# A change to a kernel

A Trainium2 kernel in raw Bass. Each change is traced through the code before it is run; then its result is given, and at the end why.

## The inputs

From the reference program:

~~~python
kernel_name = 'mk_adaln_ffn_d2_seqx_r8_380e8b'
~~~

The reference program's inputs, by name, type and shape:

~~~text
x: float32 [128, 32, 512]
cond_128: float32 [128, 128]
fside_S_0: float32 [32]
L0_cond_W0: float32 [128, 128]
L0_cond_b0: float32 [128]
L0_cond_W1: float32 [128, 128]
L0_cond_b1: float32 [128]
L0_cond_W2: float32 [128, 8]
L0_cond_b2: float32 [8]
L0_cond_weight: float32 [8, 32, 32, 1]
L0_cond_bias_k: float32 [8, 32]
L0_ffn_W_base: float32 [512, 512]
L0_ffn_b_base: float32 [512]
L0_ffn_lora_A: float32 [16, 8, 512]
L0_ffn_lora_B: float32 [16, 512, 8]
L0_ffn_router_W: float32 [16, 512]
L0_ffn_router_b: float32 [16]
L0_ffn_domain_prior: float32 [16]
L0_ffn_active: int32 [4]
L1_cond_weight: float32 [32, 8, 9]
L1_cond_c_weight: float32 [32, 128]
L1_ffn_base_W: float32 [512, 512]
L1_ffn_gate_W: float32 [28, 512]
L1_ffn_lora_A: float32 [28, 8, 512]
L1_ffn_lora_B: float32 [28, 512, 8]
~~~

## The kernel

This version passes the check below. Parts that the changes do not touch are left out, as marked.

~~~python
import numpy as np
import concourse.bass as bass
from concourse import mybir
from contextlib import ExitStack
P = 128
BATCH, CH, D = 128, 32, 512
BT = P // CH
NT = BATCH // BT
HC = D // P
NPH, NQ = 4, D // 4
GROUPS, GC, TAPS = 4, 8, 9
CG = BT * GROUPS
WIN = 12
KIM = WIN * GC
NQP = NQ + 2
E0, ACT0, R = 16, 4, 8
L0N = ACT0 * R
ZS = R + 1
Z0N = ACT0 * ZS
E1 = 28
L1N = E1 * R
H1N = L1N + E1
HB = L1N // 2
K1 = HB + 1
K0 = 3 * L0N + 5
MK = 8
UA = 3
# ... lines 28 to 30 left out
UNROLL, LAG = 4, 2
C_COND, C_W0, C_W1, C_W2, C_B2, C_B0, C_B1, C_FS, C_CW = 0, 128, 256, 384, 392, 400, 401, 402, 403
C_END = C_CW + CH
class Tile:
    def __init__(self, i, c):
        self.i, self.c = i, c
    def __add__(self, n):
        return Tile(self.i, self.c + n)
    def n(self):
        return self.c if self.i is None else self.i * UNROLL + self.c
    def mod(self, m):
        return self.c % m
    def over(self, m):
        return self.c // m if self.i is None else self.i * (UNROLL // m) + self.c // m
    def count(self, of=1, part=1):
        return self.c * of + part if self.i is None else self.i * (UNROLL * of) + (self.c * of + part)
    def live(self):
        return self.i is not None or 0 <= self.c < NT
# ... lines 49 to 56 left out
def build(nc, x, xt, pack, kw, rows_a, rows_b, router, active, b_base, w0, w1, a1, b1, wc, out):
# ... lines 58 to 62 left out
    with ctx:
        def sb(name, shape, dt=f32):
            return ctx.enter_context(nc.sbuf_tensor(name, shape, dt))
        def pb(name, banks=1):
            return ctx.enter_context(nc.psum_tensor(name, [P, banks * 512], f32))
        def sem(name):
            return ctx.enter_context(nc.semaphore(name))
        scratch = nc.dram_tensor("x1_scratch", (NT, P, NPH, NQP), f32, kind="Internal").ap()
        pack_sb = sb("pack_sb", [P, C_END])
# ... lines 72 to 78 stand in the diff
        a1_sb = sb("a1_sb", [P, HC, H1N])
        wc_sb = sb("wc_sb", [KIM, GROUPS, NPH * GC])
        w0_hi = sb("w0_hi", [P, HC, Z0N + D], f32r)
        w0_lo = sb("w0_lo", [P, HC, Z0N + D], f32r)
        w1_hi = sb("w1_hi", [P, HC, D], f32r)
        w1_lo = sb("w1_lo", [P, HC, D], f32r)
        a1_hi = sb("a1_hi", [P, HC, H1N], f32r)
        a1_lo = sb("a1_lo", [P, HC, H1N], f32r)
        b0_round = sb("b0_round", [K0, D], f32r)
        b0_stack = sb("b0_stack", [K0, D], f32r)
        b1_hi = sb("b1_hi", [K1, 2, D], f32r)
        b1_lo = sb("b1_lo", [K1, 2, D], f32r)
        mix = sb("mix", [P, NT, P])
        ident = sb("ident", [P, P])
        ident_r = sb("ident_r", [P, P], f32r)
        ones = sb("ones", [P, P])
        ones_r = sb("ones_r", [P, P], f32r)
        a0 = sb("a0", [P, HC, Z0N])
        minus_lo_row = sb("minus_lo_row", [P, 1])
        iota_e_i = sb("iota_e_i", [P, E1], i32)
        iota_e = sb("iota_e", [P, E1])
        m1 = sb("m1", [P, BATCH])
        m2 = sb("m2", [P, BATCH])
# ... lines 102 to 106 left out
        att = sb("att", [P, MK])
        att_t = sb("att_t", [MK, BATCH])
        beta0 = sb("beta0", [P, NT])
# ... lines 110 to 119 stand in the diff
        x_sb = sb("x_sb", [P, 4, D])
        xt_sb = sb("xt_sb", [P, 4, HC * P])
        xt_hi = sb("xt_hi", [P, 2, HC * P], f32r)
        xt_lo = sb("xt_lo", [P, 2, HC * P], f32r)
# ... lines 124 to 152 left out
        gate = sb("gate", [P, E1])
        g1 = sb("g1", [P, 2, K1])
# ... lines 155 to 163 stand in the diff
        ZA, ZB, ZE = 512 - Z0N - NY, 512, 512 + NY
        HALVES = {"a": (slice(ZA, ZB), slice(0, Z0N + NY)), "b": (slice(ZB, ZE), slice(Z0N + NY, Z0N + D))}
        p_z0 = p_y0[:, ZA:ZA + Z0N]
        p_x1 = p_y0[:, ZA + Z0N:ZE]
        ld_pack, ld_kw, ld_rows_a, ld_rows_b, ld_rt = sem("ld_pack"), sem("ld_kw"), sem("ld_rows_a"), sem("ld_rows_b"), sem("ld_rt")
        ld_act, ld_w1 = sem("ld_act"), sem("ld_w1")
        ld_w0 = [sem(f"ld_w0_{c}") for c in range(HC)]
        ld_a1, ld_b1, ld_wc = sem("ld_a1"), sem("ld_b1"), sem("ld_wc")
        x_loaded = [sem(f"x_loaded{n}") for n in range(4)]
        xt_loaded = [sem(f"xt_loaded{n}") for n in range(4)]
# ... lines 174 to 176 left out
        zeroed_id, ident_done, ones_done = sem("zeroed_id"), sem("ident_done"), sem("ones_done")
        iotas_done, mix_zeroed, x1_padded = sem("iotas_done"), sem("mix_zeroed"), sem("x1_padded")
        g1_padded, lomask_0, lomask_1, lomask_2, lomask_done = sem("g1_padded"), sem("lomask_0"), sem("lomask_1"), sem("lomask_2"), sem("lomask_done")
        u1_mm, m1_done = sem("u1_mm"), sem("m1_done")
        u2_mm, m2_done = sem("u2_mm"), sem("m2_done")
        am_mm, am_done, am_max_done, am_exp_done = sem("am_mm"), sem("am_done"), sem("am_max_done"), sem("am_exp_done")
        am_rec_done, att_done, att_t_mm, att_t_done = sem("am_rec_done"), sem("att_done"), sem("att_t_mm"), sem("att_t_done")
        beta1_mm, beta1_done, beta0_mm, beta0_done = sem("beta1_mm"), sem("beta1_done"), sem("beta0_mm"), sem("beta0_done")
        mix_mm, mix_act_done, mix_dve_done = sem("mix_mm"), sem("mix_act_done"), sem("mix_dve_done")
        iota_e_done, a0_done, a0_hi_done, a0_lo_done = sem("iota_e_done"), sem("a0_done"), sem("a0_hi_done"), sem("a0_lo_done")
        ident_r_done = sem("ident_r_done")
        ones_r_done, w0_hi_dve, rsw0_mm, rsw0_done = sem("ones_r_done"), sem("w0_hi_dve"), sem("rsw0_mm"), sem("rsw0_done")
        w0_hi_act, w0_lo_done = sem("w0_hi_act"), sem("w0_lo_done")
        w1_hi_done, w1_lo_done = sem("w1_hi_done"), sem("w1_lo_done")
        a1_hi_done, a1_lo_done = sem("a1_hi_done"), sem("a1_lo_done")
        b0_round_done, b0_done = sem("b0_round_done"), sem("b0_done")
        rsw1_mm, rsw1_done, b1_hi_done, b1_lo_done = sem("rsw1_mm"), sem("rsw1_done"), sem("b1_hi_done"), sem("b1_lo_done")
        zrow_mm, rs0_done, vlog_done, vall_done = sem("zrow_mm"), sem("rs0_done"), sem("vlog_done"), sem("vall_done")
        vrow_done, z_mul_done, z_add_done = sem("vrow_done"), sem("z_mul_done"), sem("z_add_done")
        rs1_mm, rs1_done = sem("rs1_mm"), sem("rs1_done")
        beta5_ones, beta5_hi, beta5_lo, beta5_done = sem("beta5_ones"), sem("beta5_hi"), sem("beta5_lo"), sem("beta5_done")
# ... lines 198 to 204 stand in the diff
        g0_lo_done, g0_beta_done = sem("g0_lo_done"), sem("g0_beta_done")
        g0_tr, g0t_done, y0_mm, x1_done = sem("g0_tr"), sem("g0t_done"), sem("y0_mm"), sem("x1_done")
# ... lines 207 to 212 left out
        x_v = x.rearrange("(t b) c h -> t (b c) h", b=BT)
# ... lines 214 to 216 left out
        def is_last(tile):
            return tile.i is None and tile.c == NT - 1
# ... lines 219 to 225 stand in the diff
                eng.wait_ge(semaphore, t.count(of, part))
        def after_dma(eng, semaphores, tile, ahead=0, count=16):
            t = tile + ahead
# ... lines 229 to 237 stand in the diff
            return a.rearrange("p r (a o) -> p a r o", o=GC)
# ... lines 239 to 278 stand in the diff
            sp.dma_start(b1_sb[0:1], b1_v[0:1]).then_inc(ld_b1, 16)
            sp.dma_start(b1_sb[1:K1], b1_v[1:K1]).then_inc(ld_b1, 16)
            def step(s):
                if (s + -1).live():
# ... lines 283 to 306 left out
        def _(pool):
# ... lines 308 to 314 left out
            pool.memset(minus_lo_row[2 * L0N:3 * L0N], -1.0).then_inc(lomask_1, 1)
            pool.wait_ge(lomask_1, 1)
            pool.affine_select(out=minus_lo_row[:], in_=minus_lo_row[:], compare_op=ALU.not_equal, fill=-1.0,
                               base=-(3 * L0N + 2), pattern=[[0, 1]], channel_multiplier=1).then_inc(lomask_2, 1)
            pool.wait_ge(lomask_2, 1)
            pool.affine_select(out=minus_lo_row[:], in_=minus_lo_row[:], compare_op=ALU.not_equal, fill=-1.0,
                               base=-(3 * L0N + 4), pattern=[[0, 1]], channel_multiplier=1).then_inc(lomask_done, 1)
# ... lines 322 to 328 stand in the diff
            pool.wait_ge(ld_rows_a, 16)
            for k in range(ACT0):
                pool.tensor_copy(a0[:, :, k * ZS:(k + 1) * ZS], rows_sb[:, :, bass.ds(experts[k], 1), :].rearrange("p c e n -> p c (e n)")
                                 ).then_inc(a0_done, 1)
            pool.wait_ge(vlog_done, 1)
# ... lines 334 to 340 stand in the diff
                        pool.wait_ge(beta5_done, 1)
                    after(pool, g0_tr, s, -1)
                    pool.tensor_copy(g0s[:, 3 * L0N:K0], beta5[:, s.n(), :]).then_inc(g0_beta_done, 1)
                if (s + -LAG).live():
                    v = s + -LAG
                    if at(v, 0):
                        pool.wait_ge(beta1_done, 1)
                    after(pool, g1_tr, v, -1)
                    pool.tensor_copy(g1[:, 1, 0:1], beta1[:, bass.ds(v.n(), 1)]).then_inc(g1_beta_done, 1)
# ... lines 350 to 356 stand in the diff
                after(act, u_mm["a"], t, -2)
                after(act, u_mm["b"], t, -2)
                nc.scalar.copy(xt_hi[:, t.mod(2)], xt_sb[:, t.mod(4)]).then_inc(xt_hi_done, 1)
            def mix_high(t):
                if t.i is None and t.c in (0, UNROLL):
                    act.wait_ge(mix_act_done, MIX_FIRST if t.c == 0 else MIX_ALL)
# ... lines 363 to 365 left out
            def u_high(t, half):
                banks, cols = HALVES[half]
                after(act, u_mm[half], t)
                after(act, mixed_mm, t, -4)
                nc.scalar.copy(u_hi[:, t.mod(4), cols], p_u[:, banks]).then_inc(u_hi_done[half], 1)
            def mix_copies(tiles, ns):
                for n in ns:
                    for b in range(BT):
                        nc.scalar.copy(*mix_blocks(tiles, n, b)).then_inc(mix_act_done, 1)
            def w0_high(c):
                act.wait_ge(ld_w0[c], 16)
# ... lines 377 to 408 stand in the diff
                    after(act, g1_tr, s, -3)
                    nc.scalar.copy(g1t_hi[:], p_g1t).then_inc(g1t_hi_done, 1)
                if (s + -LAG).live():
# ... lines 412 to 414 left out
                    nc.scalar.copy(by_group(c1_hi[:, v.mod(2)]), by_phases(c1)).then_inc(c1_hi_done, 1)
                if s.live():
# ... lines 417 to 429 stand in the diff
                    after(act, g0_tr, s)
                    nc.scalar.copy(g0t[:], p_g0t).then_inc(g0t_done, 1)
                if (s + -LAG).live():
# ... lines 433 to 458 stand in the diff
                    act.wait_ge(rsw1_mm, 1)
                    act.wait_ge(ld_b1, 32)
                    nc.scalar.copy(b1_sb[0:1, 1, :], p_rsw1).then_inc(rsw1_done, 1)
                    act.wait_ge(rsw1_done, 1)
                    nc.scalar.copy(b1_hi[:], b1_sb[:]).then_inc(b1_hi_done, 1)
            steps(act, step, 0, NT + 2, 3, 6)
        @block.vector
        def _(dve):
            V = nc.vector
            V.memset(ones[:], 1.0).then_inc(ones_done, 1)
# ... lines 469 to 498 stand in the diff
                banks, cols = HALVES[half]
                after(dve, u_hi_done[half], t)
                V.tensor_tensor(u_lo[:, t.mod(4), cols], p_u[:, banks], u_hi[:, t.mod(4), cols].bitcast(f32),
                                ALU.subtract).then_inc(u_lo_done[half], 1)
            def mix_copies(tiles, ns):
                for n in ns:
                    for b in range(BT):
                        V.tensor_copy(*mix_blocks(tiles, n, b)).then_inc(mix_dve_done, 1)
            def z_rows(tiles, n):
                count = tiles.stop - tiles.start
                V.tensor_tensor(z_add[:, tiles], rs0[:].unsqueeze(1).to_broadcast([P, count, Z0N]),
                                beta0[:, tiles].unsqueeze(2).to_broadcast([P, count, Z0N]), ALU.mult).then_inc(z_mul_done, 1)
                dve.wait_ge(z_mul_done, n)
# ... lines 512 to 562 stand in the diff
                    after_dma(dve, y_stored, v, -2)
                    V.tensor_tensor(y_sb[:, v.mod(2), :].rearrange("p (f q) -> p f q", f=NPH),
                                    y1_bank(v).rearrange("p (f q) -> p f q", f=NPH), x1[:, v.mod(4), :, 1:1 + NQ],
                                    ALU.add).then_inc(y_done, 1)
                def residual(v):
                    after(dve, y0_mm, v)
                    after_dma(dve, x_loaded, v)
                    after_dma(dve, x1_stored, v, -4)
                    V.tensor_tensor(x1[:, v.mod(4), :, 1:1 + NQ], p_x1.rearrange("p (f q) -> p f q", q=NQ),
                                    x_sb[:, v.mod(4), :].rearrange("p (f q) -> p f q", f=NPH), ALU.add).then_inc(x1_done, 1)
# ... lines 573 to 595 left out
                if s.live():
# ... lines 597 to 601 left out
                    V.tensor_tensor(g0[:].rearrange("p (s r) -> p s r", r=R), by_slot(z0[:])[:, :, 0:R],
                                    alpha[:].unsqueeze(2).to_broadcast([P, ACT0, R]), ALU.mult).then_inc(g0_done, 1)
                    after(dve, g0_done, s)
                    after(dve, g0_tr, s, -1)
                    V.tensor_copy(g0s[:, 0:3 * L0N].rearrange("p (a n) -> p a n", n=L0N)[:, 0:3:2, :],
                                  g0[:].unsqueeze(1).to_broadcast([P, 2, L0N])).then_inc(g0_hi_done, 1)
# ... lines 608 to 640 stand in the diff
                    after(dve, h1_mm, v)
                    beta = beta1[:, bass.ds(v.n(), 1)]
                    V.scalar_tensor_tensor(h1[:, L1N:H1N], rs1[:, L1N:H1N], beta, p_h1[:, L1N:H1N],
                                           ALU.mult, ALU.add).then_inc(logits_done, 1)
# ... lines 645 to 667 left out
                    V.tensor_tensor(g1[:, :, 1:K1].rearrange("p a (e r) -> p a e r", r=R),
                                    h1[:, 0:L1N].rearrange("p (a e r) -> p a e r", a=2, r=R),
                                    gate[:].rearrange("p (a e) -> p a e", a=2).unsqueeze(3).to_broadcast([P, 2, E1 // 2, R]),
# ... lines 671 to 686 stand in the diff
                    z_rows(REST, 2)
                    dve.wait_ge(z_add_done, 2)
            dve.wait_ge(x1_padded, 2)
            steps(dve, step, 0, NT + 2, 3, 6)
        @block.tensor
        def _(pe):
            mm = nc.tensor.matmul
            def hi_passes(psum, operands, start):
                for n, (lhs_hi, _, rhs_hi, rhs_lo) in enumerate(operands):
                    mm(psum, lhs_hi, rhs_hi, start=start and n == 0, stop=False)
                    mm(psum, lhs_hi, rhs_lo, start=False, stop=False)
            def lo_passes(psum, operands, stop):
                for n, (_, lhs_lo, rhs_hi, _) in enumerate(operands):
                    last = mm(psum, lhs_lo, rhs_hi, start=False, stop=stop and n == len(operands) - 1)
                return last
            def column_sums(psum, rows, hi, lo):
                for c in range(HC):
                    mm(psum, ones_r[:, 0:rows], hi[:, c], start=c == 0, stop=False)
                    last = mm(psum, ones_r[:, 0:rows], lo[:, c], start=False, stop=c == HC - 1)
                return last
            def u_operands(t, cols):
                slot = t.mod(2)
                return [(xt_hi[:, slot, c * P:(c + 1) * P], xt_lo[:, slot, c * P:(c + 1) * P], w0_hi[:, c, cols], w0_lo[:, c, cols])
                        for c in range(HC)]
            def u_half(t, half):
                banks, cols = HALVES[half]
                after(pe, xt_hi_done, t)
                after(pe, u_lo_done[half], t, -1)
                hi_passes(p_u[:, banks], u_operands(t, cols), True)
# ... lines 716 to 722 stand in the diff
            mm(p_mlp, pack_sb[:, C_W0:C_W0 + P], cond, start=True, stop=True).then_inc(u1_mm, 1)
            by_batch = [slice(b * CH, (b + 1) * CH) for b in range(BT)]
            for b in range(BT):
# ... lines 726 to 775 stand in the diff
                    after(pe, x1_done, v, -1)
                    for half in "ab":
                        banks, cols = HALVES[half]
                        ops = [(mix_hi[:, slot], mix_lo[:, slot], u_hi[:, slot, cols], u_lo[:, slot, cols])]
                        hi_passes(p_y0[:, banks], ops, True)
                        lo_passes(p_y0[:, banks], ops, half == "a").then_inc(z0_mm if half == "a" else mixed_mm, 1)
# ... lines 782 to 788 left out
                def low_rank_0(v):
# ... lines 790 to 793 left out
                    mm(p_y0[:, ZB:ZE], g0t[:], b0_stack[:, NY:D], start=False, stop=True).then_inc(y0_mm, 1)
                def conv(v):
                    after_dma(pe, win_loaded, v, 0, 16 * (WIN // NPH))
                    after(pe, c1_tr, v, -1)
                    if at(v, 0):
                        pe.wait_ge(ld_wc, 16)
# ... lines 800 to 807 stand in the diff
                            last = mm(p_cv[rows, :].rearrange("p (b g m) -> p b g m", b=BT, g=GROUPS)[:, :, g], wc_sb[:, g, :],
                                      win[:, v.mod(2)].rearrange("p (b g) q -> p b g q", g=GROUPS)[:, :, g, rows],
                                      start=True, stop=True)
                    last.then_inc(cv_mm, 1)
                def transpose_g1(v):
# ... lines 813 to 817 left out
                    for a in range(2):
                        last = nc.tensor.transpose(p_g1t[:, a, :], g1[:, a, :], ident[:])
                    last.then_inc(g1_tr, 1)
                def low_rank_1(v):
# ... lines 822 to 825 left out
                    lo_passes(y1_bank(v), ranks, True).then_inc(y1_mm, 1)
                def lows_1(v):
                    lows = [(c1_hi[:, v.mod(2), c, :], c1_lo[:, v.mod(2), c, :], a1_hi[:, c, :], a1_lo[:, c, :]) for c in range(HC)]
                    after(pe, c1_hi_done, v)
# ... lines 830 to 842 stand in the diff
                    hi_passes(y1_bank(v), full, True)
                    between()
# ... lines 845 to 857 stand in the diff
                    base_1(s + -LAG, lambda: transpose_g1(s + -LAG))
                    low_rank_1(s + -LAG)
                else:
                    if (s + -3).live() and not is_last(s + -3):
# ... lines 862 to 877 stand in the diff
                        pe.wait_ge(w1_lo_done, 1)
                        after(pe, c1_tr, s, -2)
                        column_sums(p_rsw1, 1, w1_hi, w1_lo).then_inc(rsw1_mm, 1)
                    if (s + -LAG).live():
# ... lines 882 to 896 left out
def lay_out(i):
# ... lines 898 to 906 left out
    pack[:, C_FS] = np.tile(i["fside_S_0"], BT)
    pack[:, C_CW:C_CW + CH] = i["L1_cond_c_weight"].T
    kw = np.concatenate([i["L0_cond_weight"].reshape(MK, CH * CH), i["L0_cond_bias_k"]], 1)
# ... lines 910 to 916 stand in the diff
    b1 = np.zeros((K1, 2, D), f)
    b1[1:] = by_phase(i["L1_ffn_lora_B"].transpose(0, 2, 1).reshape(L1N, D)).reshape(2, HB, D).transpose(1, 0, 2)
    wc = np.zeros((WIN // NPH, GC, NPH, GROUPS, NPH, GC), f)
    w = i["L1_cond_weight"].reshape(GROUPS, GC, GC, TAPS)
# ... lines 921 to 945 left out
~~~

## The check

Each version is built for the chip and then run in the instruction-level simulator with its race detector on. The run must end, and the outputs must be finite and agree with the reference within bounds. A version can fail by a data race, a semaphore race, a deadlock, NaN or inf, wrong values, a read of memory that it has not written, or a refusal by the build. The simulator fills memory that was never written with NaN and refuses most reads of bytes that still belong to an earlier tile.

## Change 1, to the kernel above

~~~diff
--- before.py
+++ after.py
@@ -72,7 +72,7 @@
         kw_sb = sb("kw_sb", [MK, CH * CH + CH])
         rows_sb = sb("rows_sb", [P, HC, E0, ZS])
         b1_sb = sb("b1_sb", [K1, 2, D])
-        rt_sb = sb("rt_sb", [P, 2, E0])
+        rt_sb = sb("rt_sb", [1, 2, E0])
         act_sb = sb("act_sb", [1, ACT0], i32)
         b0_raw = sb("b0_raw", [K0, D])
         w_sb = sb("w_sb", [P, HC, D])
@@ -110,10 +110,10 @@
         beta1 = sb("beta1", [P, NT])
         beta5 = sb("beta5", [P, NT, 5])
         rs0 = sb("rs0", [P, Z0N])
-        gelu_one = sb("gelu_one", [1, 1])
-        prior = sb("prior", [P, E0])
-        prior_log = sb("prior_log", [P, E0])
-        vall = sb("vall", [P, E0])
+        prior = sb("prior", [1, E0])
+        prior_log = sb("prior_log", [1, E0])
+        vall = sb("vall", [1, E0])
+        vact = sb("vact", [1, ACT0])
         vrow = sb("vrow", [P, ACT0])
         z_add = sb("z_add", [P, NT, Z0N])
         rs1 = sb("rs1", [P, H1N])
@@ -155,9 +155,9 @@
         g1t_hi = sb("g1t_hi", [K1, 2, P], f32r)
         g1t_lo = sb("g1t_lo", [K1, 2, P], f32r)
         y_sb = sb("y_sb", [P, 2, D])
-        p_u, p_y0, p_cvh = pb("p_u", 2), pb("p_y0", 2), pb("p_cvh", 2)
-        p_t, p_y1 = pb("p_t"), pb("p_y1")
-        p_cv, p_h1 = p_cvh[:, 0:512], p_cvh[:, 512:1024]
+        p_u, p_y0, p_chy, p_t = pb("p_u", 2), pb("p_y0", 2), pb("p_chy", 3), pb("p_t")
+        p_cv, p_h1, p_y1 = p_chy[:, 0:512], p_chy[:, 512:1024], p_chy[:, 1024:1536]
+        p_mix = p_chy[:, 512:1536]
         p_g1t = p_t[0:K1, 0:2 * P].rearrange("p (a n) -> p a n", a=2)
         p_g0t = p_t[0:K0, 2 * P:3 * P]
         NY = D // 2
@@ -198,7 +198,7 @@
         eps_done = sem("eps_done")
         xt_hi_done, xt_lo_done, mixt_hi_done, mixt_lo_done = sem("xt_hi_done"), sem("xt_lo_done"), sem("mixt_hi_done"), sem("mixt_lo_done")
         u_mm, u_hi_done, u_lo_done = ({h: sem(f"{name}_{h}") for h in "ab"} for name in ("u_mm", "u_hi_done", "u_lo_done"))
-        mixed_mm, gelu_loaded, exp_loaded, mix_zeroed_dve = sem("mixed_mm"), sem("gelu_loaded"), sem("exp_loaded"), sem("mix_zeroed_dve")
+        mixed_mm, vact_done, vrow_mm, copied_b = sem("mixed_mm"), sem("vact_done"), sem("vrow_mm"), sem("copied_b")
         cv_mm = sem("cv_mm")
         z0_mm, z0_done, z0_nmax_done, z0_exp_done = sem("z0_mm"), sem("z0_done"), sem("z0_nmax_done"), sem("z0_exp_done")
         z0_rec_done, alpha_done, g0_done, g0_hi_done = sem("z0_rec_done"), sem("alpha_done"), sem("g0_done"), sem("g0_hi_done")
@@ -219,7 +219,7 @@
         def at(tile, c):
             return tile.i is None and tile.c == c
         def y1_bank(tile):
-            return p_u[:, 0:512] if is_last(tile) else p_y1[:]
+            return p_u[:, 0:512] if is_last(tile) else p_y1
         def after(eng, semaphore, tile, ahead=0, of=1, part=1):
             t = tile + ahead
             if t.live():
@@ -229,9 +229,9 @@
             if t.live():
                 m = len(semaphores)
                 eng.wait_ge(semaphores[t.mod(m)], (t.over(m) + 1) * count)
-        p_mlp, p_rs0 = p_y0[:, 512:512 + P], p_y0[:, 640:640 + Z0N]
+        p_mlp, p_rs0, p_vrow = p_y0[:, 512:512 + P], p_y0[:, 640:640 + Z0N], p_y0[:, 680:680 + ACT0]
         p_am, p_att, p_beta0 = p_t[:, 0:MK], p_t[0:MK, P:2 * P], p_t[:, 2 * P:2 * P + NT]
-        p_beta1, p_rsw0, p_rs1, p_rsw1 = p_y1[:, 0:NT], p_y1[:], p_y1[:, 0:H1N], p_cv[0:1, :]
+        p_beta1, p_rsw0, p_rs1, p_rsw1 = p_cv[:, 0:NT], p_cv, p_cv[:, 0:H1N], p_cv[0:1, :]
         def by_phases(a):
             return a[:].rearrange("p (a r o) -> p a r o", r=NPH, o=GC)
         def by_group(a):
@@ -239,40 +239,44 @@
         def mix_blocks(tiles, n, b):
             rows = slice(b * CH, (b + 1) * CH)
             return (mix[rows, tiles, b * CH + n:(b + 1) * CH:BT],
-                    p_cvh[n * CH:(n + 1) * CH, :].rearrange("p (m t b) -> p t b m", b=BT, t=NT)[:, tiles, b])
+                    p_mix[n * CH:(n + 1) * CH, :].rearrange("p (m t b) -> p t b m", b=BT, t=NT)[:, tiles, b])
         def by_slot(z):
             return z.rearrange("p (s n) -> p s n", n=ZS)
         FIRST, REST = slice(0, UNROLL), slice(UNROLL, NT)
-        POOL_ZEROS = NT // 2
+        W0_ORDER = (0, 2, 1, 3)
         MIX_FIRST, MIX_ALL = BT * BT // 2, BT * BT
         @block.sync
         def _(sp):
             def load_w0(c):
                 sp.dma_start(w_sb[:, c, :], w0[:, c * D:(c + 1) * D]).then_inc(ld_w0[c], 16)
-            sp.dma_start(xt_sb[:, 0, :], xt[0]).then_inc(xt_loaded[0], 16)
-            load_w0(0)
+            def load_xt(t):
+                sp.dma_start(xt_sb[:, t % 4, :], xt[t]).then_inc(xt_loaded[t % 4], 16)
             sp.dma_start(pack_sb[:], pack).then_inc(ld_pack, 16)
-            for c in range(1, HC):
+            sp.dma_start(act_sb[:], active).then_inc(ld_act, 16)
+            sp.dma_start(kw_sb[:], kw).then_inc(ld_kw, 16)
+            load_xt(0)
+            for c in W0_ORDER:
                 load_w0(c)
-            sp.dma_start(xt_sb[:, 1, :], xt[1]).then_inc(xt_loaded[1], 16)
             sp.dma_start(rows_sb[:], rows_a.rearrange("p (c e n) -> p c e n", c=HC, e=E0)).then_inc(ld_rows_a, 16)
-            sp.dma_start(kw_sb[:], kw).then_inc(ld_kw, 16)
-            sp.dma_start(xt_sb[:, 2, :], xt[2]).then_inc(xt_loaded[2], 16)
-            for n in range(2):
-                sp.dma_start(b0_raw[3 * L0N + 3 + n:3 * L0N + 4 + n], b_base).then_inc(ld_rows_b, 16)
-            sp.dma_start(xt_sb[:, 3, :], xt[3]).then_inc(xt_loaded[3], 16)
-            sp.dma_start(x_sb[:, 0, :], x_v[0]).then_inc(x_loaded[0], 16)
-            sp.dma_start(a1_sb[:], a1.rearrange("p (c n) -> p c n", c=HC)).then_inc(ld_a1, 16)
-            sp.dma_start(x_sb[:, 1, :], x_v[1]).then_inc(x_loaded[1], 16)
-            sp.dma_start(wc_sb[:], wc.rearrange("k (g n) -> k g n", g=GROUPS)).then_inc(ld_wc, 16)
+            load_xt(1)
+            load_xt(2)
             sp.wait_ge(ld_act, 16)
             for k in range(ACT0):
                 expert = sp.value_load(act_sb[0:1, k:k + 1], min_val=0, max_val=E0 - 1)
-                for n in range(3):
-                    sp.dma_start(b0_raw[n * L0N + k * R:n * L0N + (k + 1) * R], rows_b[bass.ds(expert, 1)].rearrange("e (r d) -> (e r) d", r=R)
-                                 ).then_inc(ld_rows_b, 16)
+                sp.dma_start(b0_raw[k * R:(k + 1) * R], rows_b[bass.ds(expert, 1)].rearrange("e (r d) -> (e r) d", r=R)
+                             ).then_inc(ld_rows_b, 16)
+            for n in range(2):
+                sp.dma_start(b0_raw[3 * L0N + 3 + n:3 * L0N + 4 + n], b_base).then_inc(copied_b, 16)
+            sp.dma_start(x_sb[:, 0, :], x_v[0]).then_inc(x_loaded[0], 16)
+            sp.dma_start(a1_sb[:], a1.rearrange("p (c n) -> p c n", c=HC)).then_inc(ld_a1, 16)
+            load_xt(3)
+            sp.wait_ge(ld_rows_b, 16 * ACT0)
+            for n in range(1, 3):
+                sp.dma_start(b0_raw[n * L0N:(n + 1) * L0N], b0_raw[0:L0N]).then_inc(copied_b, 16)
+            sp.dma_start(x_sb[:, 1, :], x_v[1]).then_inc(x_loaded[1], 16)
+            sp.dma_start(wc_sb[:], wc.rearrange("k (g n) -> k g n", g=GROUPS)).then_inc(ld_wc, 16)
             sp.wait_ge(xt_lo_done, 1)
-            sp.dma_start(xt_sb[:, 0, :], xt[4]).then_inc(xt_loaded[0], 16)
+            load_xt(4)
             sp.wait_ge(w0_lo_done, HC)
             sp.dma_start(w_sb[:], w1.rearrange("p (c d) -> p c d", c=HC)).then_inc(ld_w1, 16)
             b1_v = b1.rearrange("p (a d) -> p a d", a=2)
@@ -322,7 +326,7 @@
             pool.memset(g1[:, 0, 0:1], 0.0).then_inc(g1_padded, 1)
             for f in range(2):
                 pool.memset(x1[:, :, :, f * (NQP - 1):f * (NQP - 1) + 1], 0.0).then_inc(x1_padded, 1)
-            for n in range(0, POOL_ZEROS, UNROLL):
+            for n in range(0, NT, UNROLL):
                 pool.memset(mix[:, n:n + UNROLL, :], 0.0).then_inc(mix_zeroed, 1)
             pool.wait_ge(ld_act, 16)
             experts = [pool.value_load(act_sb[0:1, k:k + 1], min_val=0, max_val=E0 - 1) for k in range(ACT0)]
@@ -334,7 +338,7 @@
             pool.tensor_tensor(vall[:], prior_log[:], rt_sb[:, 0], ALU.add).then_inc(vall_done, 1)
             pool.wait_ge(vall_done, 1)
             for k in range(ACT0):
-                pool.tensor_copy(vrow[:, k:k + 1], vall[:, bass.ds(experts[k], 1)]).then_inc(vrow_done, 1)
+                pool.tensor_copy(vact[:, k:k + 1], vall[:, bass.ds(experts[k], 1)]).then_inc(vact_done, 1)
             def step(s):
                 if s.live():
                     if at(s, 0):
@@ -350,7 +354,6 @@
             steps(pool, step, 0, NT + 1, 3, 6)
         @block.scalar
         def _(act):
-            act.dma_start(act_sb[:], active).then_inc(ld_act, 16)
             act.dma_start(rt_sb[:], router.rearrange("p (a e) -> p a e", a=2)).then_inc(ld_rt, 16)
             def xt_high(t):
                 after_dma(act, xt_loaded, t)
@@ -377,32 +380,31 @@
                 nc.scalar.copy(w0_hi[:, c, Z0N:Z0N + D], w_sb[:, c]).then_inc(w0_hi_act, 1)
             act.wait_ge(eps_done, 1)
             nc.scalar.activation(prior_log[:], prior[:], ACT.Ln).then_inc(vlog_done, 1)
-            act.wait_ge(ones_done, 1)
-            nc.scalar.activation(gelu_one[:], ones[0:1, 0:1], ACT.Gelu).then_inc(gelu_loaded, 1)
-            w0_high(0)
             act.wait_ge(u1_mm, 1)
             nc.scalar.activation(m1[:], p_mlp, ACT.Gelu, bias=pack_sb[:, C_B0:C_B0 + 1]).then_inc(m1_done, 1)
-            w0_high(1)
             act.wait_ge(u2_mm, 1)
             nc.scalar.activation(m2[:], p_mlp, ACT.Gelu, bias=pack_sb[:, C_B1:C_B1 + 1]).then_inc(m2_done, 1)
-            w0_high(2)
-            act.wait_ge(gelu_loaded, 1)
-            nc.scalar.activation(gelu_one[:], ones[0:1, 0:1], ACT.Exp).then_inc(exp_loaded, 1)
             act.wait_ge(am_max_done, 1)
             nc.scalar.activation(am_exp[:], am[:], ACT.Exp, bias=am_max[:], accum_out=am_sum[:]).then_inc(am_exp_done, 1)
-            first, second, third, fourth = (Tile(None, t) for t in range(4))
+            w0_high(1)
+            w0_high(3)
+            first, second, third = (Tile(None, t) for t in range(3))
+            xt_high(second)
             act.wait_ge(a0_done, ACT0)
             nc.scalar.copy(w0_hi[:, :, 0:Z0N], a0[:]).then_inc(a0_hi_done, 1)
-            xt_high(second)
             u_high(first, "b")
-            u_high(first, "a")
             act.wait_ge(mix_zeroed, 1)
             act.wait_ge(mix_mm, 1)
             mix_copies(FIRST, range(BT // 2))
+            u_high(first, "a")
             mix_high(first)
+            act.wait_ge(rsw0_mm, 1)
+            nc.scalar.copy(b0_raw[3 * L0N:3 * L0N + 3], p_rsw0[3 * L0N:3 * L0N + 3]).then_inc(rsw0_done, 1)
+            act.wait_ge(rsw0_done, 1)
+            act.wait_ge(ld_rows_b, 16 * ACT0)
+            act.wait_ge(copied_b, 16 * 4)
+            nc.scalar.copy(b0_round[:], b0_raw[:]).then_inc(b0_round_done, 1)
             xt_high(third)
-            u_high(second, "b")
-            u_high(second, "a")
             mix_high(second)
             def step(s):
                 if (s + -3).live():
@@ -417,13 +419,14 @@
                     after(act, z0_nmax_done, s)
                     nc.scalar.activation(z0_exp[:], by_slot(z0[:])[:, :, R], ACT.Exp, bias=z0_nmax[:],
                                          accum_out=z0_sum[:]).then_inc(z0_exp_done, 1)
-                if not at(s, 0) and (s + 2).live():
+                early = at(s, 0) or at(s, 1)
+                if not early and (s + 2).live():
                     mix_high(s + 2)
-                if at(s, 0):
+                if at(s, 1):
                     xt_high(s + 3)
-                elif (s + 4).live():
+                elif not early and (s + 4).live():
                     xt_high(s + 4)
-                t = s + (2 if at(s, 0) else UA)
+                t = s + (s.c + 1 if early else UA)
                 if t.live():
                     u_high(t, "b")
                 if s.live():
@@ -433,26 +436,20 @@
                     after(act, ntop_done, s, -LAG)
                     nc.scalar.activation(t_exp[:], top[:, 0:2], ACT.Exp, bias=ntop[:],
                                          accum_out=t_sum[:]).then_inc(t_exp_done, 1)
-                if at(s, 0):
-                    act.wait_ge(rsw0_mm, 1)
-                    act.wait_ge(ld_rows_b, 16 * 14)
-                    nc.scalar.copy(b0_raw[3 * L0N:3 * L0N + 3], p_rsw0[3 * L0N:3 * L0N + 3]).then_inc(rsw0_done, 1)
-                    act.wait_ge(rsw0_done, 1)
-                    nc.scalar.copy(b0_round[:], b0_raw[:]).then_inc(b0_round_done, 1)
                 if t.live():
                     u_high(t, "a")
                 if at(s, 0):
-                    act.wait_ge(mix_zeroed, POOL_ZEROS // UNROLL)
-                    act.wait_ge(mix_zeroed_dve, 1)
-                    mix_copies(REST, [0])
-                    u_high(s + 3, "b")
+                    act.wait_ge(mix_zeroed, NT // UNROLL)
+                if early:
+                    mix_copies(REST, [s.c])
+                    u_high(t + 1, "b")
                     mix_high(s + 2)
-                    xt_high(s + 4)
-                    u_high(s + 3, "a")
-                if at(s, 1):
-                    mix_copies(REST, [1])
+                    xt_high(t + 2)
+                    u_high(t + 1, "a")
+                if at(s, 0):
                     act.wait_ge(ld_a1, 16)
                     nc.scalar.copy(a1_hi[:], a1_sb[:]).then_inc(a1_hi_done, 1)
+                if at(s, 1):
                     act.wait_ge(ld_w1, 16)
                     nc.scalar.copy(w1_hi[:], w_sb[:]).then_inc(w1_hi_done, 1)
                 if at(s, 2):
@@ -469,30 +466,22 @@
             dve.wait_ge(ones_done, 1)
             V.tensor_copy(ones_r[:], ones[:]).then_inc(ones_r_done, 1)
             V.memset(beta5[:, :, 3:5], 1.0).then_inc(beta5_ones, 1)
-            V.memset(mix[:, POOL_ZEROS:NT, :], 0.0).then_inc(mix_zeroed_dve, 1)
             dve.wait_ge(ld_rt, 16)
             V.tensor_scalar(prior[:], rt_sb[:, 1], EPS, None, ALU.add).then_inc(eps_done, 1)
             def xt_low(t):
                 after(dve, xt_hi_done, t)
                 V.tensor_tensor(xt_lo[:, t.mod(2)], xt_sb[:, t.mod(4)], xt_hi[:, t.mod(2)].bitcast(f32),
                                 ALU.subtract).then_inc(xt_lo_done, 1)
-            first, second, third, fourth = (Tile(None, t) for t in range(4))
-            after_dma(dve, xt_loaded, first)
-            V.tensor_copy(xt_hi[:, 0], xt_sb[:, 0]).then_inc(xt_hi_done, 1)
-            xt_low(first)
-            dve.wait_ge(iotas_done, 1)
-            V.tensor_copy(iota_e[:], iota_e_i[:]).then_inc(iota_e_done, 1)
-            dve.wait_ge(ident_done, 1)
-            V.tensor_copy(ident_r[:], ident[:]).then_inc(ident_r_done, 1)
+            first, second, third = (Tile(None, t) for t in range(3))
             def mix_low(t):
                 after(dve, mixt_hi_done, t)
                 V.tensor_tensor(mix_lo[:, t.mod(4)], mix[:, t.n(), :], mix_hi[:, t.mod(4)].bitcast(f32),
                                 ALU.subtract).then_inc(mixt_lo_done, 1)
+            def w0_high(c, n):
+                dve.wait_ge(ld_w0[c], 16)
+                V.tensor_copy(w0_hi[:, c, Z0N:Z0N + D], w_sb[:, c]).then_inc(w0_hi_dve, 1)
+                dve.wait_ge(w0_hi_dve, n)
             def w0_low(c):
-                if c < HC - 1:
-                    dve.wait_ge(w0_hi_act, c + 1)
-                else:
-                    dve.wait_ge(w0_hi_dve, 1)
                 V.tensor_tensor(w0_lo[:, c, Z0N:Z0N + D], w_sb[:, c], w0_hi[:, c, Z0N:Z0N + D].bitcast(f32),
                                 ALU.subtract).then_inc(w0_lo_done, 1)
             def u_low(t, half):
@@ -512,51 +501,64 @@
                 logits = z_add[:, tiles].rearrange("p t (s n) -> p t s n", n=ZS)[:, :, :, R]
                 V.tensor_tensor(logits, logits, vrow[:].unsqueeze(1).to_broadcast([P, count, ACT0]),
                                 ALU.add).then_inc(z_add_done, 1)
-            w0_low(0)
+            after_dma(dve, xt_loaded, first)
+            V.tensor_copy(xt_hi[:, 0], xt_sb[:, 0]).then_inc(xt_hi_done, 1)
             dve.wait_ge(beta1_mm, 1)
             dve.wait_ge(ld_pack, 16)
             V.tensor_scalar(beta1[:], p_beta1, pack_sb[:, C_FS:C_FS + 1], None, ALU.add).then_inc(beta1_done, 1)
-            w0_low(1)
-            dve.wait_ge(ld_w0[HC - 1], 16)
-            V.tensor_copy(w0_hi[:, HC - 1, Z0N:Z0N + D], w_sb[:, HC - 1]).then_inc(w0_hi_dve, 1)
-            w0_low(2)
+            w0_high(0, 1)
+            w0_low(0)
             dve.wait_ge(am_mm, 1)
             V.tensor_tensor(am[:], p_am, pack_sb[:, C_B2:C_B2 + MK], ALU.add).then_inc(am_done, 1)
             dve.wait_ge(am_done, 1)
             V.tensor_reduce(am_max[:], am[:], X, ALU.max, negate=True).then_inc(am_max_done, 1)
-            w0_low(3)
+            xt_low(first)
+            w0_high(2, 2)
+            w0_low(2)
             dve.wait_ge(am_exp_done, 1)
             V.reciprocal(am_rec[:], am_sum[:]).then_inc(am_rec_done, 1)
             dve.wait_ge(am_rec_done, 1)
             V.tensor_scalar(att[:], am_exp[:], am_rec[:], None, ALU.mult).then_inc(att_done, 1)
+            dve.wait_ge(w0_hi_act, 1)
+            w0_low(1)
+            dve.wait_ge(att_t_mm, 1)
+            V.tensor_copy(att_t[:], p_att).then_inc(att_t_done, 1)
+            dve.wait_ge(w0_hi_act, 2)
+            w0_low(3)
+            xt_low(second)
             dve.wait_ge(a0_hi_done, 1)
             V.tensor_tensor(w0_lo[:, :, 0:Z0N], a0[:], w0_hi[:, :, 0:Z0N].bitcast(f32), ALU.subtract).then_inc(a0_lo_done, 1)
-            dve.wait_ge(att_t_mm, 1)
-            V.tensor_copy(att_t[:], p_att).then_inc(att_t_done, 1)
+            dve.wait_ge(iotas_done, 1)
+            V.tensor_copy(iota_e[:], iota_e_i[:]).then_inc(iota_e_done, 1)
+            dve.wait_ge(ident_done, 1)
+            V.tensor_copy(ident_r[:], ident[:]).then_inc(ident_r_done, 1)
             u_low(first, "b")
-            xt_low(second)
-            u_low(first, "a")
             dve.wait_ge(mix_zeroed, 1)
             dve.wait_ge(mix_mm, 1)
             mix_copies(FIRST, range(BT // 2, BT))
+            u_low(first, "a")
             mix_low(first)
             dve.wait_ge(beta0_mm, 1)
             V.tensor_copy(beta0[:], p_beta0).then_inc(beta0_done, 1)
             dve.wait_ge(zrow_mm, 1)
             V.tensor_copy(rs0[:], p_rs0).then_inc(rs0_done, 1)
+            dve.wait_ge(vrow_mm, 1)
+            V.tensor_copy(vrow[:], p_vrow).then_inc(vrow_done, 1)
             dve.wait_ge(beta0_done, 1)
             V.tensor_copy(beta5[:, :, 0].bitcast(f32r), beta0[:]).then_inc(beta5_hi, 1)
             dve.wait_ge(rs0_done, 1)
-            dve.wait_ge(vrow_done, ACT0)
+            dve.wait_ge(vrow_done, 1)
             z_rows(FIRST, 1)
-            xt_low(third)
-            u_low(second, "b")
-            u_low(second, "a")
             dve.wait_ge(beta5_hi, 1)
             V.tensor_tensor(beta5[:, :, 1], beta0[:], beta5[:, :, 0], ALU.subtract).then_inc(beta5_lo, 1)
             dve.wait_ge(beta5_lo, 1)
             dve.wait_ge(beta5_ones, 1)
             V.tensor_copy(beta5[:, :, 2], beta5[:, :, 0]).then_inc(beta5_done, 1)
+            dve.wait_ge(b0_round_done, 1)
+            dve.wait_ge(lomask_done, 1)
+            V.scalar_tensor_tensor(b0_stack[:], b0_round[:].bitcast(f32), minus_lo_row[0:K0], b0_raw[:],
+                                   ALU.mult, ALU.add).then_inc(b0_done, 1)
+            xt_low(third)
             def step(s):
                 def output(v):
                     after(dve, y1_mm, v)
@@ -608,33 +610,41 @@
                     after(dve, g0_hi_done, s)
                     V.tensor_tensor(g0s[:, L0N:2 * L0N], g0[:], g0s[:, 0:L0N].bitcast(f32), ALU.subtract).then_inc(g0_lo_done, 1)
                 if at(s, 0):
+                    u_low(s + 1, "b")
+                    u_low(s + 1, "a")
+                    residual(s)
+                    u_low(s + 2, "b")
+                    dve.wait_ge(mix_zeroed, NT // UNROLL)
+                    mix_copies(REST, [2])
+                    mix_low(s + 2)
+                    u_low(s + 2, "a")
+                    xt_low(s + 3)
+                if at(s, 1):
                     xt_low(s + 3)
                     u_low(s + 2, "b")
-                    dve.wait_ge(b0_round_done, 1)
-                    dve.wait_ge(lomask_done, 1)
-                    V.scalar_tensor_tensor(b0_stack[:], b0_round[:].bitcast(f32), minus_lo_row[0:K0], b0_raw[:],
-                                           ALU.mult, ALU.add).then_inc(b0_done, 1)
+                    dve.wait_ge(a1_hi_done, 1)
+                    V.tensor_tensor(a1_lo[:], a1_sb[:], a1_hi[:].bitcast(f32), ALU.subtract).then_inc(a1_lo_done, 1)
                     u_low(s + 2, "a")
                     residual(s)
+                    mix_low(s + 2)
+                    mix_copies(REST, [3])
                     u_low(s + 3, "b")
-                    dve.wait_ge(mix_zeroed, POOL_ZEROS // UNROLL)
-                    dve.wait_ge(mix_zeroed_dve, 1)
-                    mix_copies(REST, [2])
+                    dve.wait_ge(rs1_mm, 1)
+                    V.tensor_copy(rs1[:], p_rs1).then_inc(rs1_done, 1)
+                    xt_low(s + 4)
+                    u_low(s + 3, "a")
                 if (s + -3).live() and not is_last(s + -LAG):
                     output(s + -3)
-                if at(s, 1):
-                    mix_copies(REST, [3])
-                if (s + 4).live():
+                early = at(s, 0) or at(s, 1)
+                if not early and (s + 4).live():
                     xt_low(s + 4)
-                if (s + 2).live():
+                if not early and (s + 2).live():
                     mix_low(s + 2)
                 if (s + -LAG).live():
                     v = s + -LAG
                     if at(v, 0):
                         dve.wait_ge(w1_hi_done, 1)
                         V.tensor_tensor(w1_lo[:], w_sb[:], w1_hi[:].bitcast(f32), ALU.subtract).then_inc(w1_lo_done, 1)
-                        dve.wait_ge(rs1_mm, 1)
-                        V.tensor_copy(rs1[:], p_rs1).then_inc(rs1_done, 1)
                         dve.wait_ge(rs1_done, 1)
                         dve.wait_ge(beta1_done, 1)
                         dve.wait_ge(iota_e_done, 1)
@@ -671,16 +681,11 @@
                                     ALU.mult).then_inc(g1_done, 1)
                 if is_last(s + -LAG):
                     output(s + -3)
-                if at(s, 0):
-                    u_low(s + UA, "a")
-                elif (s + UA).live():
+                if not early and (s + UA).live():
                     u_low(s + UA, "b")
                     u_low(s + UA, "a")
-                if s.live() and not at(s, 0):
+                if not early and s.live():
                     residual(s)
-                if at(s, 1):
-                    dve.wait_ge(a1_hi_done, 1)
-                    V.tensor_tensor(a1_lo[:], a1_sb[:], a1_hi[:].bitcast(f32), ALU.subtract).then_inc(a1_lo_done, 1)
                 if at(s, 2):
                     dve.wait_ge(b1_hi_done, 1)
                     V.tensor_tensor(b1_lo[:], b1_sb[:], b1_hi[:].bitcast(f32), ALU.subtract).then_inc(b1_lo_done, 1)
@@ -716,7 +721,7 @@
                 after(pe, xt_lo_done, t)
                 lo_passes(p_u[:, banks], u_operands(t, cols), True).then_inc(u_mm[half], 1)
             pe.wait_ge(ones_done, 1)
-            for _ in range(12):
+            for _ in range(5):
                 mm(p_u[:, 0:P], ones[:], ones[:], start=True, stop=True)
             pe.wait_ge(ld_pack, 16)
             cond = pack_sb[:, C_COND:C_COND + BATCH]
@@ -726,50 +731,50 @@
                 last = mm(p_beta1[by_batch[b]], pack_sb[:, C_CW:C_CW + CH],
                           cond.rearrange("p (t b) -> p b t", b=BT)[:, b, :], start=True, stop=True)
             last.then_inc(beta1_mm, 1)
-            first, second, third = (Tile(None, t) for t in range(3))
+            pe.wait_ge(m1_done, 1)
+            mm(p_mlp, pack_sb[:, C_W1:C_W1 + P], m1[:], start=True, stop=True).then_inc(u2_mm, 1)
+            pe.wait_ge(m2_done, 1)
+            mm(p_am, m2[:], pack_sb[:, C_W2:C_W2 + MK], start=True, stop=True).then_inc(am_mm, 1)
+            first = Tile(None, 0)
             banks, cols = HALVES["b"]
-            def first_chunk(c):
-                pe.wait_ge(w0_lo_done, c + 1)
-                hi_passes(p_u[:, banks], u_operands(first, cols)[c:c + 1], c == 0)
+            def first_chunk(n):
+                c = W0_ORDER[n]
+                pe.wait_ge(w0_lo_done, n + 1)
+                hi_passes(p_u[:, banks], u_operands(first, cols)[c:c + 1], n == 0)
             after(pe, xt_hi_done, first)
             first_chunk(0)
-            pe.wait_ge(m1_done, 1)
-            mm(p_mlp, pack_sb[:, C_W1:C_W1 + P], m1[:], start=True, stop=True).then_inc(u2_mm, 1)
             first_chunk(1)
-            pe.wait_ge(m2_done, 1)
-            mm(p_am, m2[:], pack_sb[:, C_W2:C_W2 + MK], start=True, stop=True).then_inc(am_mm, 1)
+            pe.wait_ge(ident_done, 1)
+            pe.wait_ge(att_done, 1)
+            nc.tensor.transpose(p_att, att[:], ident[:]).then_inc(att_t_mm, 1)
             first_chunk(2)
+            pe.wait_ge(ld_kw, 16)
+            pe.wait_ge(att_t_done, 1)
+            for m in range(CH // BT):
+                last = mm(p_mix[:, m * BATCH:(m + 1) * BATCH], kw_sb[:, m * BT * CH:(m + 1) * BT * CH], att_t[:],
+                          start=True, stop=True)
+            last.then_inc(mix_mm, 1)
             first_chunk(3)
             after(pe, xt_lo_done, first)
             lo_passes(p_u[:, banks], u_operands(first, cols), True).then_inc(u_mm["b"], 1)
-            pe.wait_ge(ident_done, 1)
-            pe.wait_ge(att_done, 1)
-            nc.tensor.transpose(p_att, att[:], ident[:]).then_inc(att_t_mm, 1)
             pe.wait_ge(a0_lo_done, 1)
-            banks, cols = HALVES["a"]
-            hi_passes(p_u[:, banks], u_operands(first, cols)[0:1], True)
-            pe.wait_ge(ld_kw, 16)
-            pe.wait_ge(att_t_done, 1)
-            for m in range(CH // BT):
-                last = mm(p_cvh[:, m * BATCH:(m + 1) * BATCH], kw_sb[:, m * BT * CH:(m + 1) * BT * CH], att_t[:],
-                          start=True, stop=True)
-                if m % 2 == 1 and m < 7:
-                    hi_passes(p_u[:, banks], u_operands(first, cols)[(m + 1) // 2:(m + 3) // 2], False)
-            last.then_inc(mix_mm, 1)
-            lo_passes(p_u[:, banks], u_operands(first, cols), True).then_inc(u_mm["a"], 1)
+            u_half(first, "a")
             for b in range(BT):
                 last = mm(p_beta0[by_batch[b]], kw_sb[:, CH * CH:CH * CH + CH],
                           att_t[:].rearrange("k (t b) -> k b t", b=BT)[:, b, :], start=True, stop=True)
             last.then_inc(beta0_mm, 1)
-            u_half(second, "b")
             pe.wait_ge(ones_r_done, 1)
             column_sums(p_rs0, P, w0_hi[:, :, 0:Z0N], w0_lo[:, :, 0:Z0N]).then_inc(zrow_mm, 1)
-            u_half(second, "a")
+            pe.wait_ge(vact_done, ACT0)
+            mm(p_vrow, ones[0:1, :], vact[:], start=True, stop=True).then_inc(vrow_mm, 1)
+            pe.wait_ge(beta1_done, 1)
+            column_sums(p_rsw0, P, w0_hi[:, :, Z0N:Z0N + D], w0_lo[:, :, Z0N:Z0N + D]).then_inc(rsw0_mm, 1)
             def step(s):
                 def mixing(v):
                     slot = v.mod(4)
                     if at(v, 0):
                         pe.wait_ge(rs0_done, 1)
+                        pe.wait_ge(vrow_done, 1)
                     after(pe, u_lo_done["a"], v)
                     after(pe, u_lo_done["b"], v)
                     after(pe, mixt_lo_done, v)
@@ -800,8 +805,7 @@
                     if at(v, 1):
                         pe.wait_ge(rsw1_done, 1)
                     if at(v, 0):
-                        pe.wait_ge(mix_act_done, MIX_ALL)
-                        pe.wait_ge(mix_dve_done, MIX_ALL)
+                        pe.wait_ge(rs1_done, 1)
                     for g in range(GROUPS):
                         for j in range(P // CH):
                             rows = slice(j * CH, (j + 1) * CH)
@@ -830,13 +834,14 @@
                     after(pe, h1_done, v, -1)
                     if at(v, 0):
                         pe.wait_ge(a1_lo_done, 1)
+                        pe.wait_ge(mix_act_done, MIX_ALL)
+                        pe.wait_ge(mix_dve_done, MIX_ALL)
                     hi_passes(p_h1[:, 0:H1N], lows, True)
                     after(pe, c1_lo_done, v)
                     lo_passes(p_h1[:, 0:H1N], lows, True).then_inc(h1_mm, 1)
                 def base_1(v, between=lambda: None):
                     full = [(c1_hi[:, v.mod(2), c, :], c1_lo[:, v.mod(2), c, :], w1_hi[:, c, :], w1_lo[:, c, :]) for c in range(HC)]
                     if at(v, 0):
-                        pe.wait_ge(rs1_done, 1)
                         pe.wait_ge(w1_lo_done, 1)
                     elif not is_last(v):
                         after(pe, y_done, v, -1)
@@ -845,13 +850,6 @@
                     lo_passes(y1_bank(v), full, False)
                 if s.live():
                     mixing(s)
-                if at(s, 0):
-                    pe.wait_ge(beta1_done, 1)
-                    column_sums(p_rsw0, P, w0_hi[:, :, Z0N:Z0N + D], w0_lo[:, :, Z0N:Z0N + D]).then_inc(rsw0_mm, 1)
-                if at(s, 2):
-                    pe.wait_ge(a1_lo_done, 1)
-                    pe.wait_ge(rsw0_done, 1)
-                    column_sums(p_rs1, P, a1_hi, a1_lo).then_inc(rs1_mm, 1)
                 if is_last(s + -LAG):
                     lows_1(s + -LAG)
                     low_rank_1(s + -3)
@@ -862,16 +860,21 @@
                         low_rank_1(s + -3)
                     if (s + -LAG).live():
                         lows_1(s + -LAG)
-                    t = s + (2 if at(s, 0) else UA)
+                    early = at(s, 0) or at(s, 1)
+                    t = s + (s.c + 1 if early else UA)
                     running = t.live()
                     if running:
                         u_half(t, "b")
                         transpose_g0(s)
                         u_half(t, "a")
                         low_rank_0(s)
-                        if at(s, 0):
-                            u_half(s + UA, "b")
-                            u_half(s + UA, "a")
+                        if early:
+                            u_half(t + 1, "b")
+                            if at(s, 1):
+                                pe.wait_ge(a1_lo_done, 1)
+                                pe.wait_ge(rsw0_done, 1)
+                                column_sums(p_rs1, P, a1_hi, a1_lo).then_inc(rs1_mm, 1)
+                            u_half(t + 1, "a")
                     elif s.live():
                         transpose_g0(s)
                     if at(s, 2):
@@ -910,7 +913,7 @@
     rows_a = np.concatenate([i["L0_ffn_lora_A"], i["L0_ffn_router_W"][:, None, :]], 1)
     rows_a = rows_a.reshape(E0, ZS, HC, P).transpose(3, 2, 0, 1).reshape(P, -1)
     rows_b = by_phase(i["L0_ffn_lora_B"].transpose(0, 2, 1).reshape(P, D)).reshape(E0, R * D)
-    router = np.broadcast_to(np.concatenate([i["L0_ffn_router_b"], i["L0_ffn_domain_prior"]])[None, :], (P, 2 * E0))
+    router = np.concatenate([i["L0_ffn_router_b"], i["L0_ffn_domain_prior"]])[None, :]
     w0 = by_phase(i["L0_ffn_W_base"].T).reshape(HC, P, D).transpose(1, 0, 2)
     w1 = by_phase(i["L1_ffn_base_W"].T).reshape(NQ, NPH * D)
     a1 = np.concatenate([i["L1_ffn_lora_A"].reshape(L1N, D), i["L1_ffn_gate_W"]], 0).T.reshape(NQ, NPH * H1N)
~~~

### Trace

1. Diff in order:
- rt_sb, prior, prior_log, vall shrink to one partition; vact [1,4] is new and gelu_one goes.
- PSUM: p_u banks 0-1, p_y0 2-3, p_chy 4-6 (p_cv, p_h1, p_y1), p_t 7; p_mix = banks 5-6.
- Semaphores: vact_done, vrow_mm, copied_b in; gelu_loaded, exp_loaded, mix_zeroed_dve out.
- p_vrow = p_y0[:, 680:684]; p_beta1, p_rsw0, p_rs1 move to p_cv.
- SP: new load order, one rows_b load per expert, then SBUF copies.
- Pool: zeros all of mix, writes vact.
- ACT, DVE: prologue and steps 0 and 1 reordered; w0 chunks 0 and 2 rounded on DVE, 1 and 3 on ACT.
- PE: order 0,2,1,3; p_vrow matmul; rsw0 in the prologue; rs1 in step 1.
- Host: router is one row.

2. One-row router. The DMA fills rt_sb [1,2,16]; DVE adds EPS into prior, ACT takes Ln, Pool adds rt_sb[:,0] into vall, then copies four columns to vact. Every operand sits on partition 0. `mm(p_vrow, ones[0:1, :], vact[:], ...)` has K=1, M=128, N=4, so each partition gets the four values. PE waited on ones_done and waits `vact_done, ACT0`, which is 4 increments. The broadcast is legal and complete.

3. b0_raw. Four loads fill rows 0-31 and bring ld_rows_b to 64; SP waits 64, then copies rows 0-31 to 32-63 and 64-95. Base rows go to 99 and 100, and the copied_b total is 4*16=64. ACT writes rows 96-98 from p_rsw0, then waits rsw0_done, 64 and 64 before b0_round. All 101 rows are covered, and each DMA wait asks for the full total, so partial increments cannot satisfy it.

4. w0 order. DVE issues w0_low in order 0, 2, 1, 3, with w0_hi_dve at 1 and 2 and w0_hi_act at 1 and 2. PE's `c = W0_ORDER[n]` with `w0_lo_done, n + 1` names the same sequence. SP reloads w_sb after 4. Matches.

5. Could xt_hi_done be met by ACT's second tile instead of DVE's first? ACT's `xt_high(second)` comes after `act.wait_ge(am_max_done, 1)`, and DVE increments xt_hi_done for tile 0 earlier in its queue than am_max_done. PE and DVE waits for 1 therefore keep a fixed meaning.

6. Prologue deadlock? PE issues u1, beta1, u2, am with no need of w0. DVE supplies w0_low(0), w0_low(2), then att; PE's first_chunk(1) needs count 2, and the att transpose follows. DVE issues w0_low(1) before `att_t_mm`, so chunk 2 can proceed; mix_mm needs att_t_done, which comes next. ACT's rsw0_mm wait needs beta1_done and vact_done, both available early. No cycle.

7. Steps. s=0: t=0+1=1, so PE does u(1), u(2). s=1: t=1+2=3, so u(3), u(4). s=2 with UA=3: u(5); a middle s=10 does u(13), and at s=28 u(31) is last. ACT xt_high: 1 and 2 in the prologue, 3 at s=0, 4 and 5 at s=1, 6 at s=2. DVE xt_low has the same list, with tile 0 added in the prologue. mix_high: 0, 1, then 2, 3, 4. The printed DVE lines show mix_low for 0, 2, 3, 4; tile 1 must stand in left-out lines, as the version before also prints none.

8. Step 1 cycle? PE's u_half(4,"b") needs u_lo b(3) and xt_lo(4); DVE gives both before a1_lo. a1_hi comes at the end of ACT's s=0. PE then does rs1 after rsw0_done, and DVE reads it after u_low(4,"b"). u_half(4,"a") needs u_lo a(3), already issued. It runs through.

9. Mix banks. ACT copies n=0,1 from partitions 0-63, DVE n=2,3 from 64-127: different quadrants, so the shared banks do not collide. Counts are 8 for FIRST and 16 after s=1. Writes to p_h1 wait MIX_ALL in lows_1 at v=0, and base_1 follows that at s=2. mix_zeroed reaches 32/4=8, and both engines wait 8 before REST. Closed.

10. p_cv (bank 4) users: beta1, then rsw0 behind `pe.wait_ge(beta1_done, 1)`, rs1 behind rsw0_done, conv behind rs1_done, rsw1 behind c1_tr with conv v=1 behind rsw1_done. Each next writer waits for the last reader.

11. Bank 3 (p_y0 columns 512-1023) deserves the same question: p_mlp at 512-639, p_rs0 at 640-675, p_vrow at 680-683. p_rs0 after p_mlp is ordered through m2_done. Then PE runs
`column_sums(p_rs0, ...).then_inc(zrow_mm, 1)`, `pe.wait_ge(vact_done, ACT0)`, `mm(p_vrow, ...)`.
DVE runs `dve.wait_ge(zrow_mm, 1)`, `V.tensor_copy(rs0[:], p_rs0)`. Once zrow_mm is 1, DVE may read bank 3 on all partitions while PE writes bank 3 on all partitions. Is PE held until the read is done? Its only intervening wait is vact_done, from Pool, whose chain is act_sb, a0 copies, vlog_done, vall; nothing there follows rs0_done.

12. Does DVE order hold instead? DVE waits vrow_mm only after issuing the rs0 copy, so the copy does not wait for the p_vrow matmul. PE's rs0_done wait is in `mixing` at v=0, after p_vrow. So neither order is enforced. Columns are disjoint (676 < 680), but the Trainium skill's PSUM page says a TensorE write and a VectorE read in one bank × quadrant at the same time collide even on disjoint columns, and that the guard must be by bank, not address.

13. Could timing hide it? DVE has mix copies and u_low(first,"a") before rs0, so PE may well finish first; that is a schedule, not an order. A detector that looks only at overlapping bytes or coincidence in time might stay quiet. Elsewhere in the printed code bank sharers are kept apart by waits or quadrants.

14. Weighing: steps 2-10 close on their own lines. The one open place is bank 3, PE's p_vrow write against DVE's p_rs0 read, met in the prologue before any output. The forecast is a PSUM bank conflict reported as a data race, with some doubt whether bank sharing without byte overlap is flagged.

Verdict before the run: it fails with a data race (chance of passing: 36 in 100).

### Result

The version failed with a data race.

~~~text
PsumBankConflict: PSUM bank conflict (core 0): DVE READ(p_y0) and the earlier PE WRITE(p_y0) both use PSUM bank 3, partitions 0-31, and nothing orders them: the earlier instruction is PE instruction #58 and engine DVE is only synchronized with PE instructions through #57.
Prior Instruction I-2050 :  PE Matmult wait:S[vact_done]>=4 out=[dt.float32@p_y0_set+680:[[1024, 128], [1, 4]]] in=[dt.float32@vact_set:[[4, 1], [1, 4]], dt.float32@ones_set:[[128, 1], [1, 128]]] start_tensor_calc=True stop_tensor_calc=True tile_size=(32, 128) tile_position=(0, 0)  update:S[vrow_mm]++1
Current Instruction I-1076 : DVE TensorCopy wait:S[zrow_mm]>=1 out=[dt.float32@rs0_set:[[36, 128], [1, 36]]] in=[dt.float32@p_y0_set+640:[[1024, 128], [1, 36]]]  update:S[rs0_done]++1
~~~

## Trying a fix

Steps 11 and 12 name it: PE #58 is the `p_vrow` matmul at `p_y0` column 680, while the DVE copy of column 640 waits only `zrow_mm`, which reaches #57. The copy must wait for `vrow_mm` too; `mixing` already waits for both reads.

~~~diff
--- before.py
+++ after.py
@@ -542,6 +542,6 @@
             V.tensor_copy(beta0[:], p_beta0).then_inc(beta0_done, 1)
             dve.wait_ge(zrow_mm, 1)
+            dve.wait_ge(vrow_mm, 1)
             V.tensor_copy(rs0[:], p_rs0).then_inc(rs0_done, 1)
-            dve.wait_ge(vrow_mm, 1)
             V.tensor_copy(vrow[:], p_vrow).then_inc(vrow_done, 1)
             dve.wait_ge(beta0_done, 1)
~~~

Both DVE reads of bank 3 now follow both PE writes, and PE's next write there waits `rs0_done` and `vrow_done`. No cycle arises: the `p_vrow` matmul needs `vact_done`, whose Pool chain does not need `rs0`, and every count stays the same. The remaining risk is a second fault in the reordered prologue or steps 0 and 1, which this early stop may have hidden, perhaps in left-out lines. Chance of passing: 82 in 100.

The patched version passed the check.

The pass confirms that the `vrow_mm` wait cures the conflict and that no second fault showed; the patched version was not run on a chip. "The copy must wait for `vrow_mm` too" is too strong: PE could instead wait `rs0_done` before `mm(p_vrow, ...)`.

## Why change 1 failed

The deciding rule is in the Trainium skill's PSUM page: two engines must be kept apart by bank × quadrant, not by address, so disjoint columns are no guard.

The kernel before had no `p_vrow`: Pool wrote `vrow` itself, and the next printed PE write to that bank waited for the copy. A chip can be harmed too: by the same page an actual overlap raises `PSUM_COLLISION` and mostly corrupts the read.

The trace in hindsight. Steps 11 and 12 decided it, and they hold.

The result settles the doubt in steps 13 and 14: the checker does flag bank sharing without byte overlap. The message calls the PE write the "earlier" instruction, so PE going first did not hide the conflict.

Step 7 leaves `mix_low` for tile 1 to left-out lines, and step 9's "base_1 follows that at s=2" likewise rests on a caller that is not printed. The patched version passed with both unchanged.

To carry over. When a change adds a matmul into unused columns of a PSUM bank, check that every other engine's read or write in that bank × quadrant is ordered before or after the new write itself. A semaphore from the PE instruction just before it does not cover it.
